# A change to a kernel

A Trainium2 kernel in raw Bass. Each change is traced through the code before it is run; then its result is given, and at the end why.

## The inputs

The reference program's inputs, by name, type and shape:

~~~text
x: float32 [6250, 256]
src: int32 [106250]
dst: int32 [106250]
edge_weight: float32 [106250]
L0_gnn_W: float32 [256, 256]
L0_gnn_att_src: float32 [4, 64]
L0_gnn_att_dst: float32 [4, 64]
L0_gnn_bias: float32 [256]
L0_mix_Wqkv: float32 [256, 768]
L0_mix_Wproj: float32 [256, 256]
L0_mix_bproj: float32 [256]
L0_mix_ln_g: float32 [256]
L0_mix_ln_b: float32 [256]
L0_mix_Wg1: float32 [256, 64]
L0_mix_bg1: float32 [64]
L0_mix_Wg2: float32 [64, 256]
L0_mix_bg2: float32 [256]
L0_ffn_attention_mask: float32 [8, 1, 1, 512]
L0_ffn_wr: float32 [256, 1]
L0_ffn_br: float32 [1]
L0_ffn_w1: float32 [256, 1024]
L0_ffn_b1: float32 [1024]
L0_ffn_w2: float32 [1024, 256]
L0_ffn_b2: float32 [256]
~~~

## The kernel

This version passes the check below. Parts that the changes do not touch are left out, as marked.

~~~python
from contextlib import ExitStack
import numpy as np
import concourse.bass as bass
from concourse import mybir
F32 = mybir.dt.float32
BF16 = mybir.dt.bfloat16
I32 = mybir.dt.int32
ALU = mybir.AluOpType
ACT = mybir.ActivationFunctionType
AX_X = mybir.AxisListType.X
RMAX = bass.bass_isa.ReduceOp.max
RADD = bass.bass_isa.ReduceOp.add
P = 128
# ... lines 14 to 25 left out
GI = 4
TI = TG * GI
GE = TG * P
IE = TI * P
# ... lines 30 to 34 left out
LAG_MERGE, LAG_SUM, LAG_FF1, LAG_FF2 = 6, 7, 8, 9
def sweep(eng, lo, hi, peel, rest, body, n=2):
# ... lines 37 to 53 left out
def gps_layer(nc, x, src, dst, W, att_src, att_dst, gnn_bias, Wqkv, Wproj, bproj, ln_g, ln_b, Wg1, bg1, Wg2, bg2,
              wr, br, w1, b1, w2, b2, out, n_nodes):
    NT = x.shape[0] // P
    NI = src.shape[0] // IE
    NG = NI * GI
    KEEP = n_nodes // 2 - 1
    ROWS = NT * P + P
    XC = NT // 7
    with ExitStack() as ctx:
# ... lines 63 to 65 left out
        def S(name):
            if name not in named:
                named[name] = ctx.enter_context(nc.semaphore(name))
            return named[name]
        bank = [ctx.enter_context(nc.psum_tensor(f"bank{n}", [P, 512], F32)) for n in range(8)]
# ... lines 71 to 84 left out
        hotT = sb("hotT", [P, IE], BF16)
        ident = sb("ident", [P, P])
        ones = sb("ones", [P, P])
        iota_row = sb("iota_row", [P, P])
        iota_col = sb("iota_col", [P, 1])
# ... lines 90 to 124 left out
        wts = sb("wts", [P, NT])
# ... lines 126 to 150 left out
        flat_ring = ring[:, :, :].rearrange("p a b -> p (a b)")
# ... lines 152 to 161 left out
        V = nc.vector
        A = nc.scalar
        T = nc.tensor
        def chain(eng, name):
            count = [0]
            def then(ins):
                count[0] += 1
                ins.then_inc(S(name), 1)
            def settle():
                eng.wait_ge(S(name), count[0])
            return then, settle
        with nc.Block() as block:
# ... lines 174 to 200 left out
            def _(sp):
                sp.dma_start(ed_i[:, 0:IE], src.rearrange("(k e) -> k e", e=IE)).then_inc(S("edges_in"), 16)
                sp.dma_start(ed_i[:, IE:2 * IE], dst.rearrange("(k e) -> k e", e=IE)).then_inc(S("edges_in"), 16)
                for o, i in wide:
                    sp.dma_start(o, i).then_inc(S("weights_in"), 16)
                with nc.allow_non_contiguous_dma(reason="small columns"):
                    for o, i in columns:
                        sp.dma_start(o, i).then_inc(S("weights_in"), 16)
                for n in range(7):
                    sp.dma_start(big[:, n * XC:(n + 1) * XC, :],
                                 x.rearrange("(t p) c -> p t c", p=P)[:, n * XC:(n + 1) * XC, :]).then_inc(S(f"x{n}_in"), 16)
                sp.wait_ge(S("breaks_made"), 1)
                for h in range(HEADS):
                    sp.dma_start(brk_d[:, :, h, :], br_f.rearrange("k (g e) -> k g e", g=GI)).then_inc(S("lists_out"), 16)
                sp.wait_ge(S("dloc_made"), 1)
                sp.dma_start(dloc_d, dl_b).then_inc(S("lists_out"), 16)
                sp.wait_ge(S("zeroed"), 1)
                sp.dma_start(adst_d[NT * P:ROWS, :], zero[:, 0:SPLIT // 2].bitcast(BF16)).then_inc(S("zeros_out"), 16)
                sp.wait_ge(S("weights_in"), n_weights)
            @block.gpsimd
            def _(pool):
                pool.iota(iota_i[:, :], pattern=[[1, P]], base=0, channel_multiplier=0).then_inc(S("pool_made"), 1)
                pool.iota(iota_ci[:, :], pattern=[[0, 1]], base=0, channel_multiplier=1).then_inc(S("pool_made"), 1)
# ... lines 224 to 262 left out
            def _(dve):
# ... lines 264 to 271 left out
                V.tensor_scalar(ident[:, :], iota_row[:, :], iota_col[:, 0:1], None, ALU.is_equal).then_inc(S("ident_made"), 1)
# ... lines 273 to 283 left out
                V.tensor_copy(dl_b.rearrange("k (g j p) -> k g j p", g=GI, j=TG), dl_f.rearrange("k (g p j) -> k g j p", g=GI, j=TG)).then_inc(S("dloc_made"), 1)
# ... lines 285 to 354 left out
            def _(act):
                for n in range(2):
                    act.wait_ge(S("root_asked"), n + 1)
                    e = xs[:, 0, 192:192 + NT]
                    A.activation(e, e, ACT.Sqrt).then_inc(S("root_made"), 1)
            @block.tensor
            def _(pe):
                pe.wait_ge(S("ident_made"), 1)
                pe.wait_ge(S("lists_made"), 1)
                for n, lists in enumerate((ed_f[:, 0:IE], dl_f, br_f)):
                    for half in range(2):
                        if n:
                            pe.wait_ge(S("lists_copied"), 2 * n - 1 + half)
                        for q in range(8 * half, 8 * half + 8):
                            at = lists.rearrange("k (g p j) -> k g p j", g=GI, j=TG)[:, q // TG, :, q % TG]
                            mm = T.transpose(bank[2 + half][:, (q % 8) * NI:(q % 8 + 1) * NI], at, ident[0:NI, 0:NI])
                        mm.then_inc(S("lists_turned"), 1)
                pe.wait_ge(S("lnb_spread"), CT)
                for t in range(CT):
                    mm = T.matmul(bank[0][:, 0:GH], sc[:, 0, t * P:(t + 1) * P], wa_s[:, t, C + 2 * HEADS:WA],
                                  start=(t == 0), stop=(t == CT - 1))
                mm.then_inc(S("lnb_used"), 1)
        gate_cols = slice(C + 2 * HEADS, WA)
        feat = parts[:, :, :, :].rearrange("p u a b -> p u (a b)")
        with nc.Block() as block:
            @block.sync
            def _(sp):
                def clear(t):
                    sp.dma_start(parts_d[:, bass.ds(t * P, P), :].rearrange("n p c -> p n c"),
                                 zero[:, 0:SW].unsqueeze(1).to_broadcast([P, 2, SW])).then_inc(S("zeros_out"), 16)
# ... lines 385 to 401 left out
            @block.vector
            def _(dve):
                def first(i, u):
                    if not known_below(i, 2):
                        dve.wait_ge(S("turned"), i - 1)
                    V.tensor_scalar(xs[:, u, :], big[:, bass.ds(i, 1), :].rearrange("p a c -> p (a c)"),
                                    mean[:, bass.ds(i, 1)], rstd[:, bass.ds(i, 1)], ALU.subtract,
# ... lines 409 to 436 left out
                def body(i, u):
                    if not isinstance(i, int) or i + 1 < NT:
                        second(i + 1, 1 - u)
                    if not isinstance(i, int) or i + 2 < NT:
# ... lines 441 to 449 left out
            @block.scalar
            def _(act):
                def keep_turned(i, u):
                    act.wait_ge(S("turn_copied"), i + 1)
                    A.activation(xnT[:, bass.ds(i, 1), :].rearrange("p a c -> p (a c)"), sa[:, u, :],
                                 ACT.Copy).then_inc(S("xnT_kept"), 1)
                def body(i, u):
                    if not isinstance(i, int) or i + 1 < NT:
                        keep_turned(i + 1, 1 - u)
                    act.wait_ge(S("keys_done"), i + 1)
                    A.activation(big[:, bass.ds(i, 1), :].rearrange("p a c -> p (a c)"), bank[4 + u][:, 0:C],
                                 ACT.Identity, bias=padneg[:, bass.ds(i, 1)]).then_inc(S("keys_kept"), 1)
                    act.wait_ge(S("hid_asked"), i + 1)
                    if not known_below(i, 2):
                        act.wait_ge(S("hid_turned"), i - 1)
                    A.activation(sd[:, u, 0:GH], sc[:, u, 0:GH], ACT.Gelu).then_inc(S("hid_made"), 1)
                keep_turned(0, 0)
                sweep(act, 0, NT, 4, 3, body)
            @block.tensor
            def _(pe):
                def turn(i, u):
# ... lines 471 to 473 left out
                    for t in range(CT):
                        mm = T.transpose(bank[u][:, t * P:(t + 1) * P], xs[:, u, t * P:(t + 1) * P], ident[:, :])
                    mm.then_inc(S("turned"), 1)
                def products(i, u):
# ... lines 478 to 480 left out
                    for t in range(CT):
                        mm = T.matmul(bank[2 + u][:, 0:WA], sa[:, u, t * P:(t + 1) * P], wa_s[:, t, :],
# ... lines 483 to 486 left out
                    for t in range(CT):
                        mm = T.matmul(bank[4 + u][:, 0:C], sa[:, u, t * P:(t + 1) * P], wk_s[:, t, :],
                                      start=(t == 0), stop=(t == CT - 1))
                    mm.then_inc(S("keys_done"), 1)
                def hidden(i, u):
# ... lines 492 to 494 left out
                    T.matmul(bank[6 + u][0:GH, 0:P], sd[:, u, 0:GH], ident[:, :], start=True, stop=True).then_inc(S("hid_turned"), 1)
                def body(i, u):
                    if not isinstance(i, int) or i + 1 < NT:
# ... lines 498 to 514 left out
        with nc.Block() as block:
            @block.gpsimd
            def _(pool):
                pool.partition_all_reduce(cmax, rmax, P, RMAX).then_inc(S("cmax_made"), 1)
                pool.wait_ge(S("order_checked"), 1)
                then, settle = chain(pool, "pool3")
                then(pool.partition_all_reduce(bad[:, 3:4], bad[:, 2:3], P, RADD))
                settle()
                then(pool.tensor_scalar(bad[0:1, 0:1], bad[0:1, 3:4], 1.0, None, ALU.min))
                settle()
                then(pool.tensor_copy(bad_i[:, :], bad[0:1, 0:1]))
                then(pool.tensor_scalar(g_tmp, g_first, -1.0, float(NT * P), ALU.mult, ALU.add))
                settle()
                then(pool.tensor_scalar(g_tmp, g_tmp, bad[0:1, 0:1], None, ALU.mult))
                settle()
                then(pool.tensor_tensor(g_tmp, g_tmp, g_first, ALU.add))
                settle()
                then(pool.tensor_copy(write_i[:, :], g_tmp))
                settle()
            @block.sync
            def _(sp):
                sp.wait_ge(S("adst_split"), 3)
                with nc.allow_non_contiguous_dma(reason="small rows"):
                    sp.dma_start(adst_d[0:NT * P, :].rearrange("(t p) c -> p t c", p=P), adst_p[:, :, :]
                                 ).then_inc(S("adst_out"), 16)
                sp.wait_ge(S("adst_out"), 16)
                sp.wait_ge(S("zeros_out"), 16 * (NT + 2))
            @block.vector
            def _(dve):
                then, settle = chain(dve, "dve3")
                for u in range(2):
                    V.tensor_copy(idx[:, u, :], srcT[:, u, :]).then_inc(S("idx_made"), 1)
                then(V.tensor_reduce(bad[0:NI, 0:1], rises, AX_X, ALU.add))
                then(V.tensor_reduce(bad[0:1, 1:2], g_viol, AX_X, ALU.add))
                settle()
                V.tensor_tensor(bad[:, 2:3], bad[:, 0:1], bad[:, 1:2], ALU.add).then_inc(S("order_checked"), 1)
                then(V.scalar_tensor_tensor(less_mean[:, :], mean[:, :], -1.0, rstd[:, :], ALU.mult, ALU.mult))
                for n in range(3):
                    part = adst_p[:, :, n * HEADS:(n + 1) * HEADS]
                    V.tensor_copy(part, adst_s[:, :, :]).then_inc(S("adst_split"), 1)
                    if n < 2:
                        dve.wait_ge(S("adst_split"), n + 1)
                        then(V.tensor_tensor(adst_s[:, :, :], adst_s[:, :, :], part, ALU.subtract))
                        settle()
# ... lines 559 to 562 left out
        def every_tile(eng, body):
            with eng.If(eng.value_load(bad_i[0:1, 0:1], min_val=0, max_val=1) > 0):
                body(0)
                with eng.Fori(1, NI * TI) as i:
                    body(i)
        with nc.Block() as block:
            @block.sync
            def _(sp):
                def body(i):
                    if not known_below(i, 1):
                        sp.wait_ge(S("gen_put"), 16 * i)
                    with nc.allow_non_contiguous_dma(reason="a column of indices"):
                        for n, a in enumerate((src, dst)):
                            sp.dma_start(gen_i[:, n:n + 1], a.rearrange("(t p) -> t p", p=P)[bass.ds(i, 1), :]
                                         .rearrange("a p -> p a")).then_inc(S("gen_in"), 16)
                every_tile(sp, body)
            @block.gpsimd
            def _(pool):
                def body(i):
                    made, put, new = number(pool, i + 1), number(pool, 16 * i), number(pool, i + 1)
                    pool.wait_ge(S("idx_made"), 2)
                    pool.wait_ge(S("gen_clamped"), made)
                    if not known_below(i, 1):
                        pool.wait_ge(S("gen_put"), put)
                    for to, table, n in ((g_rows[:, 0:AW], feat_d, 0), (g_dst, adst_d, 2), (g_held, part_d[0], 2)):
                        pool.indirect_dma_start(out=to, out_offset=None, in_=table,
                                                in_offset=bass.IndirectOffsetOnAxis(ap=gen_i[:, n:n + 1], axis=0)
                                                ).then_inc(S("gen_rows"), 16)
                    pool.wait_ge(S("idx_made"), 2)
                    pool.wait_ge(S("gen_new"), new)
                    pool.indirect_dma_start(out=part_d[0], out_offset=bass.IndirectOffsetOnAxis(ap=gen_i[:, 2:3], axis=0),
                                            in_=g_new, in_offset=None).then_inc(S("gen_put"), 16)
                every_tile(pool, body)
            @block.tensor
            def _(pe):
                def body(i):
                    pe.wait_ge(S("gen_spread"), 5 * i + 1)
                    T.matmul(bank[0][:, 0:P], g_spread[:, 0, :], ident[:, :], start=True, stop=True
                             ).then_inc(S("gen_turned"), 1)
                    pe.wait_ge(S("gen_spread"), 5 * i + 5)
                    for h in range(HEADS):
                        mm = T.matmul(bank[1][:, h * P:(h + 1) * P], g_spread[:, h, :], ident[:, :], start=True, stop=True)
                    mm.then_inc(S("gen_turned"), 1)
                    pe.wait_ge(S("gen_scaled"), 2 * i + 2)
                    T.matmul(bank[2][:, 0:AW], g_same, g_rows[:, 0:AW], start=True, stop=True).then_inc(S("gen_summed"), 1)
                every_tile(pe, body)
            @block.scalar
            def _(act):
                def body(i):
                    act.wait_ge(S("gen_asked"), 2 * i + 2)
                    A.activation(m[:, 32:40], m[:, 24:32], ACT.Exp).then_inc(S("gen_exp"), 1)
                every_tile(act, body)
            @block.vector
            def _(dve):
                steps_of_tile = [0]
                def body(i):
                    count = [0]
                    def then(ins):
                        count[0] += 1
                        ins.then_inc(S("gen_dve"), 1)
                    def settle():
                        dve.wait_ge(S("gen_dve"), steps_of_tile[0] * i + count[0])
# ... lines 625 to 627 left out
                    then(V.tensor_scalar(m[:, 0:1], m[:, 0:1], float(ROWS - 1), None, ALU.min))
                    settle()
                    V.tensor_copy(gen_i[:, 2:3], m[:, 0:1]).then_inc(S("gen_clamped"), 1)
                    V.tensor_scalar(g_spread[:, 0, :], ones[:, :], m[:, 0:1], None, ALU.mult).then_inc(S("gen_spread"), 1)
                    dve.wait_ge(S("gen_turned"), 2 * i + 1)
                    then(V.tensor_scalar(g_same, bank[0][:, 0:P], m[:, 0:1], None, ALU.is_equal))
                    settle()
                    then(V.tensor_scalar(g_pen, g_same, 1.0, BIG, ALU.subtract, ALU.mult))
                    dve.wait_ge(S("gen_rows"), 48 * i + 48)
                    then(V.tensor_reduce(m[:, 4:8], g_dst.rearrange("p (n h) -> p h n", n=3), AX_X, ALU.add))
# ... lines 638 to 642 left out
                    for h in range(HEADS):
                        V.tensor_scalar(g_spread[:, h, :], ones[:, :], m[:, 4 + h:5 + h], None, ALU.mult
                                        ).then_inc(S("gen_spread"), 1)
                    dve.wait_ge(S("gen_turned"), 2 * i + 2)
                    then(V.tensor_tensor(g_max, bank[1][:, :].rearrange("p (h n) -> p h n", h=HEADS),
                                         g_pen.unsqueeze(1).to_broadcast([P, HEADS, P]), ALU.add))
                    then(V.tensor_scalar(m[:, 12:13], g_held[:, SW - 1:SW], 1.0, BIG, ALU.subtract, ALU.mult))
                    settle()
                    then(V.tensor_reduce(m[:, 8:12], g_max, AX_X, ALU.max))
# ... lines 652 to 655 left out
                    V.tensor_tensor(m[:, 24:28], m[:, 16:20], m[:, 20:24], ALU.subtract).then_inc(S("gen_asked"), 1)
                    V.tensor_tensor(m[:, 28:32], m[:, 4:8], m[:, 20:24], ALU.subtract).then_inc(S("gen_asked"), 1)
# ... lines 658 to 660 left out
                    V.tensor_tensor(feats, feats, m[:, 36:40].unsqueeze(2).to_broadcast([P, HEADS, HD]), ALU.mult
                                    ).then_inc(S("gen_scaled"), 1)
                    then(V.tensor_tensor(g_new[:, 0:C].rearrange("p (h d) -> p h d", h=HEADS),
                                         g_held[:, 0:C].rearrange("p (h d) -> p h d", h=HEADS),
                                         m[:, 32:36].unsqueeze(2).to_broadcast([P, HEADS, HD]), ALU.mult))
# ... lines 666 to 673 left out
        bk_e, bk_t, bk_m, bk_o = bank[0], bank[1], bank[4], bank[5]
        MCOL = TI * SPLIT
        slot = [slice(u * TI, (u + 1) * TI) for u in range(2)]
        def tile(a, i):
            return a[:, bass.ds(i, 1), :].rearrange("p a c -> p (a c)")
        def by_head(a):
            return a.rearrange("p (h d) -> p h d", h=HEADS)
        def steps(eng, parts_of_body):
# ... lines 682 to 688 stand in the diff
            loop_to = NI - 2 - NI % 2
            with eng.Fori(loop_from // 2, loop_to // 2) as half:
                for u in range(2):
                    body(half * 2 + u, u)
            for k in range(loop_to, NT + LAG_FF2):
                body(k, k % 2)
        CHUNKS = [(0, 12)] + [(n, n + 4) for n in range(12, 44, 4)] + [(44, NT)]
# ... lines 696 to 707 stand in the diff
                def fill(k, u):
                    for g in range(GI):
                        made, used = number(pool, k + 1), None
                        if not known_below(k, 2):
                            used = number(pool, GI * (k - 2) + g + 1)
                        pool.wait_ge(S("idx_made"), 2)
                        if g == 0:
                            pool.wait_ge(S("idx_made"), made)
                        if used is not None:
# ... lines 717 to 722 stand in the diff
                    return sp.value_load(base_i[0:1, bass.ds(k * GI + g, 1)], min_val=0, max_val=n_nodes - 1)
                def prefetch(k, u):
                    if not known_below(k, 1):
                        sp.wait_ge(S("hotT_made"), k)
                    sp.dma_start(dlb[:, :], dloc_d[bass.ds(k, 1), :].to_broadcast([P, IE])).then_inc(S("dlb_in"), 16)
                    first = [base(k, g) for g in range(GI)]
                    if not known_below(k, 2):
                        sp.wait_ge(S("scores_done"), k - 1)
                    for g in range(GI):
# ... lines 732 to 742 left out
                def windows(k, u):
                    for g in range(GI):
                        first = sp.value_load(write_i[0:1, bass.ds(k * GI + g, 1)], min_val=0, max_val=NT * P)
                        sp.wait_ge(S("sums_kept"), GI * k + g + 1)
# ... lines 747 to 750 left out
                def load_node(i, u):
                    upto = i + LAG_MERGE - 1
                    upto = number(sp, 32 * (min(upto, NI) if isinstance(i, int) else upto))
# ... lines 754 to 773 left out
                def context(k, u):
                    lo, hi = CHUNKS[k]
                    sweep(sp, lo + 4 if lo else 0, min(hi + 4, NT), 0 if lo else 4, 0, load_again, n=4)
# ... lines 777 to 784 left out
                steps(sp, [CONTEXT_A(context), MERGE(load_node), (0, NI - 1, ahead), WINDOWS(windows), CONTEXT_B(context),
                           (0, NI - 1, breaks_ahead)])
            @block.vector
            def _(dve):
                keys = lambda i: big[:, bass.ds(i, 1), :].rearrange("p a c -> p (a c)")
                def less(i):
                    V.tensor_tensor(keys(i), keys(i), cmax, ALU.subtract).then_inc(S("keys_less"), 1)
                def context_tile(i, u):
                    if not isinstance(i, int) or i + 2 < NT:
# ... lines 794 to 798 left out
                def context(k, u):
                    lo, hi = CHUNKS[k]
                    sweep(dve, lo, hi, 2 if lo == 0 else 0, 3 if hi == NT else 0, context_tile)
                def fold(k, u):
                    then, settle = chain(dve, "dve_fold")
# ... lines 804 to 831 left out
                def one_hots(k, u):
                    dve.wait_ge(S("dlb_in"), 16 * k + 16)
                    if not known_below(k, 1):
                        dve.wait_ge(S("scores_done"), k)
                    V.tensor_scalar(hotT[:, :], dlb[:, :], iota_col[:, 0:1], None, ALU.is_equal
                                    ).then_inc(S("hotT_made"), 1)
                def hots_ahead(k, u):
                    one_hots(k + 1, 1 - u)
                def edge_hot(k, g):
                    if not known_below(k, 1):
                        dve.wait_ge(S("sums_done"), GI * (k - 1) + g + 1)
                    tiles = slice(g * TG, (g + 1) * TG)
                    V.tensor_tensor(hot[:, tiles, :], iota_row[:, :].unsqueeze(1).to_broadcast([P, TG, P]),
                                    dlocT[:, bass.ds(k, 1), tiles].rearrange("p a q -> p (a q)").unsqueeze(2)
                                    .to_broadcast([P, TG, P]), ALU.is_equal).then_inc(S("hot_made"), 1)
                def edge_hots(k, u):
                    for g in range(GI):
                        edge_hot(k, g)
                def merge_weights(i, u):
                    m = mg[:, u, :]
                    dve.wait_ge(S(f"node_in{u}"), 24 * (i - u) + 48)
                    V.tensor_scalar(m[:, 0:2], parts[:, u, :, SW - 1], 1.0, BIG, ALU.subtract, ALU.mult
                                    ).then_inc(S("merge_steps"), 1)
                    dve.wait_ge(S("merge_steps"), 8 * i + 1)
                    V.tensor_tensor(m[:, 2:10].rearrange("p (n h) -> p n h", n=2), parts[:, u, :, C + HEADS:C + 2 * HEADS],
                                    m[:, 0:2].unsqueeze(2).to_broadcast([P, 2, HEADS]), ALU.add).then_inc(S("merge_steps"), 1)
# ... lines 858 to 860 left out
                    V.tensor_tensor(m[:, 14:22].rearrange("p (n h) -> p n h", n=2),
                                    m[:, 2:10].rearrange("p (n h) -> p n h", n=2),
                                    m[:, 10:14].unsqueeze(1).to_broadcast([P, 2, HEADS]), ALU.subtract
                                    ).then_inc(S("merge_asked"), 1)
                def scores(k, u):
                    to = lk[:, u, :, :].rearrange("p j x -> p (j x)")
                    dve.wait_ge(S("scores_done"), k + 1)
                    V.tensor_reduce(to.rearrange("p (q h) -> p q h", h=HEADS),
                                    bk_e[:, 0:MCOL].rearrange("p (q n h) -> p q h n", n=3, h=HEADS), AX_X, ALU.add
                                    ).then_inc(S("dst_summed"), 1)
                    for g in range(GI):
                        dve.wait_ge(S(f"rows_in{u}{g}"), 32 * (k - u) + 64)
                    if not (isinstance(k, int) and k + 2 >= NI):
# ... lines 874 to 878 left out
                    four = lk[:, u, :, :].rearrange("p j (g h) -> p j g h", g=GI)
                    V.tensor_tensor(four, four, ring[:, slot[u], C:C + HEADS].rearrange("p (g j) h -> p j g h", g=GI),
# ... lines 881 to 893 left out
                def differences(k, u):
# ... lines 895 to 897 left out
                    V.tensor_tensor(diff[:, :, :].rearrange("p j x -> p (j x)"),
                                    lk[:, u, :, :].rearrange("p j x -> p (j x)"), bk_e[:, MCOL:MCOL + TG * TI],
                                    ALU.subtract).then_inc(S("diff_made"), 1)
                    last = lastT[:, bass.ds(k, 1), :].rearrange("p a q -> p (a q)")
                    V.tensor_tensor(ring[:, slot[u], C + HEADS:C + 2 * HEADS].rearrange("p (g j) h -> p j g h", g=GI),
                                    bk_e[:, MCOL:MCOL + TG * TI].rearrange("p (j g h) -> p j g h", j=TG, g=GI),
                                    last.rearrange("p (g j) -> p j g", g=GI).unsqueeze(3)
                                    .to_broadcast([P, TG, GI, HEADS]), ALU.mult).then_inc(S("maxcol_made"), 1)
# ... lines 906 to 908 left out
                def messages(k, u):
                    dve.wait_ge(S("ex_made"), k + 1)
                    for g in range(GI):
                        rows = ring[:, u * TI + g * TG:u * TI + (g + 1) * TG, :]
                        feats = rows[:, :, 0:C].rearrange("p q (h d) -> p q h d", h=HEADS)
                        V.tensor_tensor(feats, feats, rows[:, :, C:C + HEADS].unsqueeze(3)
                                        .to_broadcast([P, TG, HEADS, HD]), ALU.mult).then_inc(S("scaled"), 1)
                def merge(i, u):
# ... lines 917 to 924 left out
                    V.scalar_tensor_tensor(m[:, 42:46], m[:, 38:42], 0.0, m[:, 38:42], ALU.is_equal, ALU.add
# ... lines 926 to 929 left out
                    V.tensor_tensor(two(m[:, 50:58]), two(m[:, 22:30]), m[:, 46:50].unsqueeze(1)
                                    .to_broadcast([P, 2, HEADS]), ALU.mult).then_inc(S("merge_steps"), 1)
                    dve.wait_ge(S("merge_steps"), 8 * i + 8)
                    for n, to in enumerate((sa[:, u, :], parts[:, u, 1, 0:C])):
                        V.tensor_tensor(by_head(to), by_head(parts[:, u, n, 0:C]),
                                        m[:, 50 + 4 * n:54 + 4 * n].unsqueeze(2).to_broadcast([P, HEADS, HD]), ALU.mult
# ... lines 936 to 940 left out
                def normed(i, u):
# ... lines 942 to 944 left out
                    V.tensor_scalar(xn2, sd[:, u, :], bn[:, u, 6:7], bn[:, u, 9:10], ALU.subtract, ALU.mult
                                    ).then_inc(S("xn2_made"), 1)
                    dve.wait_ge(S("xn2_made"), i + 1)
                    if not known_below(i, 1):
                        dve.wait_ge(S("routed"), i)
# ... lines 950 to 953 left out
                    V.tensor_tensor(wts[:, bass.ds(i, 1)], mg[:, u, 60:61], padneg[:, bass.ds(i, 1)], ALU.add
                                    ).then_inc(S("routed"), 1)
                def sums(i, u):
# ... lines 957 to 962 left out
                    dve.wait_ge(S("gnn_added"), i + 1)
                    V.tensor_tensor(sd[:, u, :], sd[:, u, :], xs[:, u, :], ALU.add).then_inc(S("x1_made"), 1)
                    dve.wait_ge(S("x1_made"), i + 1)
                    V.bn_stats(bn[:, u, 0:6], sd[:, u, :]).then_inc(S("bn_made"), 1)
                    dve.wait_ge(S("idx_made"), 2)
                    dve.wait_ge(S("bn_made"), i + 1)
                    V.bn_aggr(bn[:, u, 6:8], bn[:, u, 0:6]).then_inc(S("var_made"), 1)
                V.memset(exp_sum, 0.0).then_inc(S("exp_zeroed"), 1)
# ... lines 971 to 981 stand in the diff
                    act.wait_ge(S("keys_less"), i + 1)
                    keys = big[:, bass.ds(i, 1), :].rearrange("p a c -> p (a c)")
                    A.activation(keys, keys, ACT.Exp).then_inc(S("keys_exp"), 1)
                    if not isinstance(i, int) or i + 1 < NT:
                        renorm(i + 1, (u + 1) % 4)
                def renorm(i, u):
                    if not known_below(i, 2):
# ... lines 989 to 992 left out
                def context(k, u):
                    lo, hi = CHUNKS[k]
                    sweep(act, lo, hi, 4 if lo == 0 else 0, 1 if hi == NT else 0, context_tile, n=4)
                def exps(k, u):
                    act.wait_ge(S("diff_made"), k + 1)
                    A.activation(ring[:, slot[u], C:C + HEADS].rearrange("p (g j) h -> p j g h", g=GI),
                                 diff[:, :, :].rearrange("p j (g h) -> p j g h", g=GI), ACT.Exp).then_inc(S("ex_made"), 1)
# ... lines 1000 to 1007 left out
                def keep_one(k, g):
                    act.wait_ge(S("sums_done"), GI * k + g + 1)
                    if not (known_below(k, 1) and g < 2):
                        act.wait_ge(S(f"window_out{g % 2}"), 16 * (2 * k + g // 2))
                    A.activation(wout[:, g % 2, :], bank[2 + g % 2][:, 0:SW], ACT.Copy).then_inc(S("sums_kept"), 1)
                def keep_first(k, u):
                    keep_one(k, 0)
                def keep_others(k, u):
                    for g in range(1, GI):
# ... lines 1017 to 1040 left out
                context(0, 0)
                steps(act, [CONTEXT_A(context), FF1(inverse_root), WINDOWS(keep_first), MERGE(merge_exp), WINDOWS(keep_others),
                            MERGE(gates), FF1(keep_turned), CONTEXT_B(context), EDGES(exps), FF1(hidden)])
            @block.tensor
            def _(pe):
                def context_tile(i, u):
                    pe.wait_ge(S("keys_exp"), i + 1)
                    pe.wait_ge(S("renormed"), i + 1)
                    s, e = known_below(i, 1), isinstance(i, int) and i == NT - 1
                    for t in range(CT):
                        mm = T.matmul(bank[4 + t][:, 0:C], sc[:, u, t * P:(t + 1) * P],
                                      big[:, bass.ds(i, 1), :].rearrange("p a c -> p (a c)"), start=s, stop=e)
                    mm.then_inc(S("context_added"), 1)
                def context(k, u):
                    lo, hi = CHUNKS[k]
                    sweep(pe, lo, hi, 2 if lo == 0 else 0, 2 if hi == NT else 0, context_tile)
                def fold(k, u):
                    pe.wait_ge(S("exp_added"), NT)
                    T.matmul(bank[6][0:1, 0:C], ones[:, 0:1], exp_sum, start=True, stop=True).then_inc(S("exp_summed"), 1)
                    pe.wait_ge(S("totals_kept"), 1 + CT)
                    for t in range(CT):
                        mm = T.matmul(bank[7][:, t:t + 1], totals[:, t * P:(t + 1) * P], ones[0:1, 0:1], start=True, stop=True)
                    mm.then_inc(S("sums_turned"), 1)
                    pe.wait_ge(S("wqv_in"), 32)
                    for t in range(CT):
                        for c in range(CT):
                            mm = T.matmul(bank[6][:, t * P:(t + 1) * P], sc[:, c, t * P:(t + 1) * P],
                                          feat[:, c, t * P:(t + 1) * P], start=(c == 0), stop=(c == CT - 1))
                        mm.then_inc(S("context_made"), 1)
                    for t in range(CT):
                        for c in range(CT):
                            mm = T.transpose(bank[4 + t][:, c * P:(c + 1) * P], wq_s[:, c, t * P:(t + 1) * P], ident[:, :])
# ... lines 1073 to 1075 left out
                    for c in range(CT):
                        for t in range(CT):
                            mm = T.matmul(bank[7][:, c * C + t * P:c * C + (t + 1) * P], sa[:, t, c * P:(c + 1) * P],
                                          xs[:, 0, t * P:(t + 1) * P], start=True, stop=True)
                    mm.then_inc(S("folded"), 1)
                def mixer(i, u):
# ... lines 1082 to 1085 left out
                    for t in range(CT):
                        for c in range(CT):
                            mm = T.matmul(bk_m[:, t * P:(t + 1) * P], wqc_s[:, c, t * P:(t + 1) * P],
# ... lines 1089 to 1094 left out
                    for t in range(CT):
                        mm = T.matmul(bk_m[:, C + t * P:C + (t + 1) * P], wg2_s[:, t * P:(t + 1) * P], hidT[:, u, :],
                                      start=True, stop=True)
                    mm.then_inc(S("gate_done"), 1)
                def scores(k, u):
# ... lines 1100 to 1103 left out
                    for g in range(GI):
                        for j in range(TG):
                            q = j * GI + g
                            mm = T.matmul(bk_e[:, q * SPLIT:(q + 1) * SPLIT], hotT[:, (g * TG + j) * P:(g * TG + j + 1) * P],
                                          stat[:, u, g, :], start=True, stop=True)
                    mm.then_inc(S("scores_done"), 1)
                def turn_scores(k, u):
                    pe.wait_ge(S("leaky_made"), k + 1)
                    if isinstance(k, int) and k <= LAG_SUM:
# ... lines 1113 to 1116 left out
                    for j in range(TG):
                        mm = T.transpose(bk_t[0:TI, :].rearrange("r (e j) -> r j e", j=TG)[:, j, :], lk[:, u, j, :],
                                         ident[:, :])
                    mm.then_inc(S("scores_turned"), 1)
                def turn_maxima(k, u):
                    pe.wait_ge(S("max_made"), k + 1)
                    for j in range(TG):
                        mm = T.matmul(bk_e[:, MCOL + j * TI:MCOL + (j + 1) * TI],
# ... lines 1125 to 1127 left out
                def ff2(i, u):
# ... lines 1129 to 1131 left out
                    for m in range(FT):
                        mm = T.matmul(bk_o[:, 0:C], hT[:, m, :], w2_s[:, m, :], start=(m == 0), stop=(m == FT - 1))
# ... lines 1134 to 1140 left out
                def window_sums(k, u, groups):
                    for g in groups:
                        pe.wait_ge(S("hot_made"), GI * k + g + 1)
                        pe.wait_ge(S("scaled"), GI * k + g + 1)
                        if not (known_below(k, 1) and g < 2):
                            pe.wait_ge(S("sums_kept"), GI * k + g - 1)
                        for j in range(TG):
                            q = u * TI + g * TG + j
                            mm = T.matmul(bank[2 + g % 2][:, 0:SW], hot[:, g * TG + j, :], ring[:, q, 0:SW],
                                          start=(j == 0), stop=(j == TG - 1))
                        mm.then_inc(S("sums_done"), 1)
                def project(i, u):
# ... lines 1153 to 1155 left out
                    if not (isinstance(i, int) and i + LAG_SUM >= NI):
                        pe.wait_ge(S("forth_made"), i + LAG_SUM + 1)
                    for t in range(CT):
                        mm = T.matmul(bk_t[:, 0:C], sc[:, u, t * P:(t + 1) * P], wproj_s[:, t, :],
                                      start=(t == 0), stop=(t == CT - 1))
                    mm.then_inc(S("proj_done"), 1)
                def turn_normed(i, u):
# ... lines 1163 to 1165 left out
                    for t in range(CT):
                        mm = T.transpose(bank[7][:, t * P:(t + 1) * P], xn2[:, t * P:(t + 1) * P], ident[:, :])
                    mm.then_inc(S("xn2_turned"), 1)
                def ff1(i, u):
                    pe.wait_ge(S("xn2T_kept"), i + 1)
                    for m in range(FT):
                        if m % 4 == 0 and not known_below(i, 1):
                            pe.wait_ge(S("gelu_made"), FT * (i - 1) + m + 4)
                        for t in range(CT):
# ... lines 1175 to 1276 stand in the diff
            @block.sync
            def _(sp):
                to = out.rearrange("(t p) c -> p t c", p=P)
                for n in range(7):
                    sp.wait_ge(S("result_made"), (n + 1) * XC)
                    sp.dma_start(to[:, n * XC:(n + 1) * XC, :], xnT[:, n * XC:(n + 1) * XC, :]).then_inc(S("result_out"), 16)
                sp.wait_ge(S("result_out"), 16 * 7)
_INS = ["x", "src", "dst", "L0_gnn_W", "L0_gnn_att_src", "L0_gnn_att_dst", "L0_gnn_bias", "L0_mix_Wqkv",
# ... lines 1285 to 1307 left out
~~~

## The check

Each version is built for the chip and then run in the instruction-level simulator with its race detector on. The run must end, and the outputs must be finite and agree with the reference within bounds. A version can fail by a data race, a semaphore race, a deadlock, NaN or inf, wrong values, a read of memory that it has not written, or a refusal by the build. The simulator fills memory that was never written with NaN and refuses most reads of bytes that still belong to an earlier tile. The race detector takes semaphore waits and drains, with what follows from them, as order. Queue order serves between TensorE's matmuls and transposes, except in the row-tile case below; on another engine it does not order a compute instruction's write after an earlier compute instruction's read, whatever the distance. It also counts as data races, when nothing orders them, two engines on one PSUM bank and 32-partition quadrant, reads included; two matmuls from different row tiles of one tiling mode into one bank and quadrant; and two Pool instructions in which different Q7 cores both read or both write the same 16 partitions, the cores being counted from each operand's start partition. A wait on an engine's compute instruction covers its earlier compute instructions. Most reads of SBUF or PSUM bytes last written under another tensor's name are refused, padding included.

## Change 1, to the kernel above

~~~diff
--- before.py
+++ after.py
@@ -682,7 +682,7 @@
             loop_from = LAG_FF2 + 2 + (LAG_FF2 % 2)
             def body(k, u):
                 for lo, hi, f in parts_of_body:
-                    if (lo <= k < hi) if isinstance(k, int) else hi > loop_from:
+                    if lo <= (k if isinstance(k, int) else loop_from) < hi:
                         f(k - lo, (u - lo) % 2)
             for k in range(loop_from):
                 body(k, k % 2)
@@ -696,12 +696,26 @@
         CONTEXT_A = lambda f: (0, 5, lambda k, u: f(2 * k + 1, u))
         CONTEXT_B = lambda f: (0, 4, lambda k, u: f(2 * k + 2, u))
         FOLD = lambda f: (5, 6, f)
+        ROUNDS = 8
+        SEARCH = [lambda f, k=NT + LAG_FF1 - 1 + n: (k, k + 1, f) for n in range(2)]
+        DIGITS = [0, 2, ROUNDS]
         EDGES = lambda f: (0, NI, f)
         WINDOWS = lambda f: (1, NI + 1, f)
         MERGE = lambda f: (LAG_MERGE, NT + LAG_MERGE, f)
         SUM = lambda f: (LAG_SUM, NT + LAG_SUM, f)
         FF1 = lambda f: (LAG_FF1, NT + LAG_FF1, f)
         FF2 = lambda f: (LAG_FF2, NT + LAG_FF2, f)
+        tail = flat_ring[:, 0:64 * P].rearrange("p (a b) -> p a b", b=P)
+        lower, jtab = tail[:, 0, :], tail[:, 1, 0:15].bitcast(I32)
+        v_s = tail[:, 2, 0:NT]
+        cmp_s = tail[:, 4:12, :].rearrange("p a b -> p (a b)")[:, 0:15 * NT].rearrange("p (j t) -> p j t", j=15)
+        cand = tail[:, 12, 0:15]
+        cnt = tail[:, 13, 0:15]
+        one = lambda n: tail[:, 14, n:n + 1]
+        t_bits, sign, want, dig, more, thr, need = (one(n) for n in range(7))
+        dig_i = one(8)
+        eq_s, gt_s, pre_s, off_s, sel_s = (tail[:, 16 + n, 0:NT] for n in range(5))
+        tot_s = tail[:, 21, 0:NT]
         with nc.Block() as block:
             @block.gpsimd
             def _(pool):
@@ -717,6 +731,9 @@
                             pool.wait_ge(S("sums_done"), used)
                         gather(pool, u, g)
                 steps(pool, [EDGES(fill)])
+                pool.wait_ge(S("scores_done"), NI)
+                pool.iota(hotT[:, 0:30].bitcast(I32), pattern=[[1, 15]], base=1, channel_multiplier=0
+                          ).then_inc(S("digits_made"), 1)
             @block.sync
             def _(sp):
                 def base(k, g):
@@ -971,11 +988,83 @@
                 dve.wait_ge(S("exp_zeroed"), 1)
                 less(0)
                 less(1)
+                then, settle = chain(dve, "dve5")
+                n_counts = [0]
+                def total():
+                    settle()
+                    V.tensor_copy(off_s[:, 0:1], cnt[:, 0:1]).then_inc(S("counted"), 1)
+                    n_counts[0] += 1
+                    dve.wait_ge(S("totalled"), n_counts[0])
+                    return bank[(n_counts[0] - 1) % 2]
+                def find_sign(k, u):
+                    dve.wait_ge(S("sums_done"), GI * NI)
+                    dve.wait_ge(S("routed"), NT)
+                    then(V.tensor_scalar(lower, iota_row[:, :], iota_col[:, 0:1], None, ALU.is_gt))
+                    then(V.memset(cnt, 0.0))
+                    settle()
+                    then(V.tensor_scalar(sel_s, wts[:, :], 0.0, 0.0, ALU.is_ge, ALU.add, accum_out=cnt[:, 0:1]))
+                    b = total()
+                    then(V.tensor_scalar(dig, b[:, 0:1], float(KEEP), None, ALU.is_ge))
+                    settle()
+                    then(V.tensor_scalar(sign, dig, 2.0, -1.0, ALU.mult, ALU.add))
+                    then(V.tensor_scalar(want, dig, float(2 * KEEP - NT * P - 1), float(NT * P + 1 - KEEP), ALU.mult, ALU.add))
+                    settle()
+                    then(V.tensor_scalar(v_s, wts[:, :], sign, None, ALU.mult))
+                    then(V.memset(t_bits, 0.0))
+                    dve.wait_ge(S("digits_made"), 1)
+                def find_digits(lo, hi):
+                    for r in range(lo, hi):
+                        shift = 28 - 4 * r
+                        J = 7 if r == 0 else 15
+                        settle()
+                        then(V.tensor_scalar(jtab, hotT[:, 0:30].bitcast(I32), shift, None, ALU.logical_shift_left))
+                        settle()
+                        then(V.tensor_tensor(cand[:, 0:J].bitcast(I32), jtab[:, 0:J], t_bits.bitcast(I32).to_broadcast([P, J]),
+                                             ALU.bitwise_or))
+                        settle()
+                        then(V.tensor_tensor(cmp_s[:, 0:J, :], v_s.unsqueeze(1).to_broadcast([P, J, NT]),
+                                             cand[:, 0:J].unsqueeze(2).to_broadcast([P, J, NT]), ALU.is_ge))
+                        settle()
+                        then(V.tensor_reduce(cnt[:, 0:J], cmp_s[:, 0:J, :], AX_X, ALU.add))
+                        b = total()
+                        then(V.tensor_scalar(sel_s[:, 0:J], b[:, 0:J], want, 0.0, ALU.is_ge, ALU.add, accum_out=dig))
+                        settle()
+                        then(V.tensor_scalar(dig_i.bitcast(I32), dig, float(1 << shift), None, ALU.mult))
+                        settle()
+                        then(V.tensor_tensor(t_bits.bitcast(I32), t_bits.bitcast(I32), dig_i.bitcast(I32), ALU.bitwise_or))
+                def select(k, u):
+                    settle()
+                    then(V.tensor_tensor(thr, t_bits, sign, ALU.mult))
+                    settle()
+                    then(V.tensor_scalar(gt_s, wts[:, :], thr, 0.0, ALU.is_gt, ALU.add, accum_out=cnt[:, 0:1]))
+                    V.tensor_scalar(eq_s, wts[:, :], thr, None, ALU.is_equal).then_inc(S("ties_made"), 1)
+                    b = total()
+                    then(V.tensor_scalar(need, b[:, 0:1], -1.0, float(KEEP), ALU.mult, ALU.add))
+                    dve.wait_ge(S("ties_counted"), 1)
+                    then(V.tensor_copy(tot_s, bank[3][:, 0:NT]))
+                    then(V.memset(sel_s, 0.0))
+                    settle()
+                    then(V.tensor_tensor_scan(pre_s, tot_s, sel_s, 0.0, ALU.add, ALU.add))
+                    settle()
+                    then(V.tensor_tensor(pre_s, pre_s, tot_s, ALU.subtract))
+                    settle()
+                    then(V.tensor_tensor(pre_s, pre_s, bank[2][:, 0:NT], ALU.add))
+                    settle()
+                    then(V.tensor_scalar(pre_s, pre_s, need, None, ALU.is_lt))
+                    settle()
+                    then(V.tensor_tensor(pre_s, pre_s, eq_s, ALU.mult))
+                    settle()
+                    then(V.tensor_tensor(sel_s, pre_s, gt_s, ALU.add))
+                    settle()
+                    then(V.tensor_tensor(sel_s, sel_s, wts[:, :], ALU.mult))
+                    settle()
                 one_hots(0, 0)
                 context(0, 0)
                 steps(dve, [CONTEXT_A(context), WINDOWS(messages), SUM(products), EDGES(scores), MERGE(merge_weights), FF1(normed),
                             MERGE(merge), EDGES(maxima), CONTEXT_B(context), EDGES(edge_hots), FF2(outputs), EDGES(differences),
-                            (0, NI - 1, hots_ahead), SUM(sums), FOLD(fold)])
+                            (0, NI - 1, hots_ahead), SUM(sums), FOLD(fold),
+                            SEARCH[0](find_sign), *(SEARCH[n](lambda k, u, n=n: find_digits(DIGITS[n], DIGITS[n + 1]))
+                                                    for n in range(2)), SEARCH[1](select)])
             @block.scalar
             def _(act):
                 def context_tile(i, u):
@@ -1175,102 +1264,23 @@
                             mm = T.matmul(bank[6 + m // 4][:, (m % 4) * P:(m % 4 + 1) * P], w1_s[:, t, m * P:(m + 1) * P],
                                           xn2T[:, t * P:(t + 1) * P], start=(t == 0), stop=(t == CT - 1))
                         mm.then_inc(S("ff1_done"), 1)
+                def totals_of(lo, hi):
+                    for n in range(lo, hi):
+                        pe.wait_ge(S("counted"), n + 1)
+                        T.matmul(bank[n % 2][:, 0:15], ones[:, :], cnt, start=True, stop=True).then_inc(S("totalled"), 1)
+                def ties(k, u):
+                    pe.wait_ge(S("ties_made"), 1)
+                    pe.wait_ge(S("sums_kept"), GI * NI)
+                    T.matmul(bank[2][:, 0:NT], lower, eq_s, start=True, stop=True)
+                    T.matmul(bank[3][:, 0:NT], ones[:, :], eq_s, start=True, stop=True).then_inc(S("ties_counted"), 1)
                 context(0, 0)
                 steps(pe, [CONTEXT_A(context), EDGES(scores), WINDOWS(first_sums), MERGE(mixer), WINDOWS(other_sums), EDGES(turn_scores),
-                           CONTEXT_B(context), FF2(ff2), FF1(turn_normed), EDGES(turn_maxima), SUM(project), FF1(ff1), FOLD(fold)])
-        ROUNDS = 8
-        tail = flat_ring[:, 0:64 * P].rearrange("p (a b) -> p a b", b=P)
-        lower, jtab = tail[:, 0, :], tail[:, 1, 0:15].bitcast(I32)
-        v_s = tail[:, 2, 0:NT]
-        cmp_s = tail[:, 4:12, :].rearrange("p a b -> p (a b)")[:, 0:15 * NT].rearrange("p (j t) -> p j t", j=15)
-        cand = tail[:, 12, 0:15]
-        cnt = tail[:, 13, 0:15]
-        one = lambda n: tail[:, 14, n:n + 1]
-        t_bits, sign, want, dig, more, thr, need = (one(n) for n in range(7))
-        dig_i = one(8)
-        eq_s, gt_s, pre_s, off_s, sel_s = (tail[:, 16 + n, 0:NT] for n in range(5))
-        tot_s = tail[:, 21, 0:NT]
-        n_steps = ROUNDS + 2
+                           CONTEXT_B(context), FF2(ff2), FF1(turn_normed), EDGES(turn_maxima), SUM(project), FF1(ff1), FOLD(fold),
+                           SEARCH[0](lambda k, u: totals_of(0, 1 + DIGITS[1])),
+                           SEARCH[1](lambda k, u: totals_of(1 + DIGITS[1], ROUNDS + 2)), SEARCH[1](ties)])
         with nc.Block() as block:
-            @block.gpsimd
-            def _(pool):
-                pool.iota(hotT[:, 0:30].bitcast(I32), pattern=[[1, 15]], base=1, channel_multiplier=0
-                          ).then_inc(S("digits_made"), 1)
-            @block.tensor
-            def _(pe):
-                for n in range(n_steps):
-                    pe.wait_ge(S("counted"), n + 1)
-                    T.matmul(bank[n % 2][:, 0:15], ones[:, :], cnt, start=True, stop=True).then_inc(S("totalled"), 1)
-                pe.wait_ge(S("ties_made"), 1)
-                T.matmul(bank[2][:, 0:NT], lower, eq_s, start=True, stop=True)
-                T.matmul(bank[3][:, 0:NT], ones[:, :], eq_s, start=True, stop=True).then_inc(S("ties_counted"), 1)
             @block.vector
             def _(dve):
-                then, settle = chain(dve, "dve5")
-                n_counts = [0]
-                def total():
-                    settle()
-                    V.tensor_copy(off_s[:, 0:1], cnt[:, 0:1]).then_inc(S("counted"), 1)
-                    n_counts[0] += 1
-                    dve.wait_ge(S("totalled"), n_counts[0])
-                    return bank[(n_counts[0] - 1) % 2]
-                then(V.tensor_scalar(lower, iota_row[:, :], iota_col[:, 0:1], None, ALU.is_gt))
-                then(V.memset(cnt, 0.0))
-                settle()
-                then(V.tensor_scalar(sel_s, wts[:, :], 0.0, 0.0, ALU.is_ge, ALU.add, accum_out=cnt[:, 0:1]))
-                b = total()
-                then(V.tensor_scalar(dig, b[:, 0:1], float(KEEP), None, ALU.is_ge))
-                settle()
-                then(V.tensor_scalar(sign, dig, 2.0, -1.0, ALU.mult, ALU.add))
-                then(V.tensor_scalar(want, dig, float(2 * KEEP - NT * P - 1), float(NT * P + 1 - KEEP), ALU.mult, ALU.add))
-                settle()
-                then(V.tensor_scalar(v_s, wts[:, :], sign, None, ALU.mult))
-                then(V.memset(t_bits, 0.0))
-                dve.wait_ge(S("digits_made"), 1)
-                for r in range(ROUNDS):
-                    shift = 28 - 4 * r
-                    J = 7 if r == 0 else 15
-                    settle()
-                    then(V.tensor_scalar(jtab, hotT[:, 0:30].bitcast(I32), shift, None, ALU.logical_shift_left))
-                    settle()
-                    then(V.tensor_tensor(cand[:, 0:J].bitcast(I32), jtab[:, 0:J], t_bits.bitcast(I32).to_broadcast([P, J]),
-                                         ALU.bitwise_or))
-                    settle()
-                    then(V.tensor_tensor(cmp_s[:, 0:J, :], v_s.unsqueeze(1).to_broadcast([P, J, NT]),
-                                         cand[:, 0:J].unsqueeze(2).to_broadcast([P, J, NT]), ALU.is_ge))
-                    settle()
-                    then(V.tensor_reduce(cnt[:, 0:J], cmp_s[:, 0:J, :], AX_X, ALU.add))
-                    b = total()
-                    then(V.tensor_scalar(sel_s[:, 0:J], b[:, 0:J], want, 0.0, ALU.is_ge, ALU.add, accum_out=dig))
-                    settle()
-                    then(V.tensor_scalar(dig_i.bitcast(I32), dig, float(1 << shift), None, ALU.mult))
-                    settle()
-                    then(V.tensor_tensor(t_bits.bitcast(I32), t_bits.bitcast(I32), dig_i.bitcast(I32), ALU.bitwise_or))
-                settle()
-                then(V.tensor_tensor(thr, t_bits, sign, ALU.mult))
-                settle()
-                then(V.tensor_scalar(gt_s, wts[:, :], thr, 0.0, ALU.is_gt, ALU.add, accum_out=cnt[:, 0:1]))
-                V.tensor_scalar(eq_s, wts[:, :], thr, None, ALU.is_equal).then_inc(S("ties_made"), 1)
-                b = total()
-                then(V.tensor_scalar(need, b[:, 0:1], -1.0, float(KEEP), ALU.mult, ALU.add))
-                dve.wait_ge(S("ties_counted"), 1)
-                then(V.tensor_copy(tot_s, bank[3][:, 0:NT]))
-                then(V.memset(sel_s, 0.0))
-                settle()
-                then(V.tensor_tensor_scan(pre_s, tot_s, sel_s, 0.0, ALU.add, ALU.add))
-                settle()
-                then(V.tensor_tensor(pre_s, pre_s, tot_s, ALU.subtract))
-                settle()
-                then(V.tensor_tensor(pre_s, pre_s, bank[2][:, 0:NT], ALU.add))
-                settle()
-                then(V.tensor_scalar(pre_s, pre_s, need, None, ALU.is_lt))
-                settle()
-                then(V.tensor_tensor(pre_s, pre_s, eq_s, ALU.mult))
-                settle()
-                then(V.tensor_tensor(sel_s, pre_s, gt_s, ALU.add))
-                settle()
-                then(V.tensor_tensor(sel_s, sel_s, wts[:, :], ALU.mult))
-                settle()
                 for t in range(NT):
                     V.scalar_tensor_tensor(xnT[:, t, :], big[:, t, :], sel_s[:, t:t + 1], xnT[:, t, :], ALU.mult, ALU.add
                                            ).then_inc(S("result_made"), 1)
~~~

### Trace

1. The hunks in order.
- `steps`: the part test becomes `lo <= (k if isinstance(k, int) else loop_from) < hi`.
- Before the large block: `ROUNDS` and the `tail` views of `flat_ring` move up, and `SEARCH` and `DIGITS` are new.
- Pool: an `iota` into `hotT` after `steps`, behind `scores_done` at NI.
- DVE: `find_sign`, `find_digits` and `select` become step parts. They use chain `dve5`, ring bytes, `cnt`, banks 0 to 3, `counted`, `totalled`, `ties_made` and `digits_made`.
- PE: `totals_of` writes banks 0 and 1, and `ties` writes banks 2 and 3 behind `sums_kept`.
- The last block loses its Pool and PE parts and keeps the `result_made` loop on DVE and the output DMAs.

2. The part test. `LAG_FF2` is 9, so `loop_from` = 9 + 2 + 1 = 12. Every old part that ran in the loop has `lo` at most 9, so adding `lo <= 12` drops none of them. `FOLD` has `hi` 6 and stays out, as before. SEARCH has `lo` NT+7 and NT+8. Under the old test its large `hi` would have put it into the loop, and the new test keeps it out. The final Python range runs to NT+LAG_FF2-1 = NT+8, so each SEARCH part is traced exactly once with an integer k. The Python counters `n_counts` and `count` are therefore exact.

3. Lambdas. `lambda f, k=NT + LAG_FF1 - 1 + n: (k, k + 1, f)` binds k early: NT+7 for n=0, NT+8 for n=1. `lambda k, u, n=n: find_digits(DIGITS[n], DIGITS[n + 1])` is called with two arguments and gives rounds 0..1, then 2..7. Order on DVE: at NT+7 `find_sign` then digits(0,2), at NT+8 digits(2,8) then `select`. That is the old sequence cut into pieces.

4. Counts. DVE posts `counted` once in `find_sign`, 8 times in the digits and once in `select`, 10 in all. PE runs `totals_of(0, 3)` at NT+7 and `totals_of(3, 10)` at NT+8. At NT+7 DVE needs 1 + 2 = 3 totals, which matches. The third total is n=2 in bank 0, and `bank[(n_counts[0] - 1) % 2]` gives bank 0.

5. Could the engines block each other? At NT+7 DVE runs `normed` for i = NT-1, `outputs` for NT-2, then the search. PE runs `ff2` for NT-2, `turn_normed` and `ff1` for NT-1, then totals. `ff1` waits for `xn2T_kept` from ACT, which rests on `turn_normed` and on DVE's `normed`; both precede the search on their queues. The `gelu_made` wait in `ff1` names tile NT-2, issued by ACT one step earlier. At NT+8 PE runs `ff2` for NT-1 before its totals, and DVE runs `outputs` before its digits. `ties` follows `totals_of`; DVE posts `ties_made` before the tenth `counted` and waits for `ties_counted` after the tenth `totalled`. No cycle appears.

6. Do the waits of `find_sign` come true? `routed` at NT is posted by `normed` of tile NT-1, earlier in the same DVE step. `sums_done` at GI*NI comes from PE's windows at k = NI. `load_node` uses `min(upto, NI)` with upto = i + 5, so the last node tile can ask for at most NT+4 windows; as it needs all the edges, NI is at most about NT+4. That lies before NT+7. Satisfied.

7. Ring bytes. `tail` covers the first 8192 floats per partition, which the gathers, `exps`, `differences` and `messages` write and PE's `window_sums` reads. PE waits for `scaled` before each window. DVE waits for `sums_done` at GI*NI before its first tail write, `lower`. That wait covers PE's reads, and through `scaled` and `ex_made` DVE's and ACT's earlier accesses and the gathers behind `rows_in`. This matters because DVE queue order alone does not cover a write after a read. Could an FF buffer lie under these bytes in the left-out aliases? FF1 and FF2 run from k = 8 and 9 while the ring is in use up to k = NI, so a per-tile FF buffer there would already have broken the passing kernel.

8. `hotT`. Pool waits for `scores_done` at NI, so PE's last read is over, and DVE's last `one_hots` precedes that through the `hotT_made` dependency of the scores (its wait line is left out). `hots_ahead` stops at k = NI-2, writing index NI-1, so nothing later overwrites the digits. DVE waits for `digits_made` before `jtab` reads them. The name is the same, so no stale-name read arises. An iota into SBUF is legal on Pool.

9. PSUM banks 0 and 1. `bk_e` is last read by DVE for edges, long before. `bk_t` is written by `project` at k up to NT+6; ACT's list holds no SUM part, while DVE's holds `products` and `sums`, so the reader of the projection is on DVE, whose exact lines are left out. Total n=1 waits for `counted` 2, which follows every DVE read of step NT+6. Neither `ff2` (bank 5), `turn_normed` (bank 7) nor `ff1` (6 and 7) touches these banks, so the overlap at the tail stays apart. The Trainium skill's PSUM page calls for guarding by bank and quadrant. Between totals, DVE's read of a bank is settled before its next `counted`, so a later matmul into that bank is ordered.

10. Banks 2 and 3. ACT's `keep_one` reads them; `ties` waits for `sums_kept` at GI*NI, the last copy. DVE reads them after `ties_counted`, which is on the second of the two matmuls; the skill's TensorE page gives in-order completion of matmuls, so the first is covered. PE's `lower` and `eq_s` come before `ties_made` on DVE.

11. Search-internal hazards. Splitting could drop a settle at a seam. `find_digits` opens each round with `settle()`, and `select` opens with one. `cnt` is rewritten only after `totalled`, so PE's read and the copy into `off_s` are done. `dig`, `dig_i` and `t_bits` are each settled between uses. `outputs` runs between the two digit groups and touches none of the tail by step 7.

12. `wts`. All columns are written by `normed`; `routed` at NT guards the read. A change of `wts` inside `outputs` would matter, as the search now precedes the last one, but its lines are left out; the printed write in `normed` already forms the final weight with `padneg`.

13. The last block. `select` ends with `settle()`, so `sel_s` is complete before the block ends. The remaining loop reads `sel_s`, `big` and `xnT` behind the block boundary, in the same state as before. `result_made` still has one producer. No removed wait is left without its counterpart.

14. Weighing. No fault is found. The riskiest new accesses are the totals in bank 1 beside the projection, closed by `pe.wait_ge(S("counted"), n + 1)`, and the ring reuse, closed by `dve.wait_ge(S("sums_done"), GI * NI)`. The residual doubt lies in left-out lines. The forecast is a pass.

Verdict before the run: it passes the check (chance of passing: 85 in 100).

### Result

The version passed the check.

## Why change 1 passed

A near version deadlocked:

~~~text
DeadlockException: Deadlock detected!
simulate(): machine quiescent with 40 timeline(s) still parked — deadlock:
  Core 0: PE waits for DVE, DVE waits for PE.
  The program has branches, so an instruction said to be still to come may never run.
  Core 0: PE is stuck at I-9590 (Matmult, kernel.py:1271): counted (Sem244) is 0 and must be >= 1. DVE I-6215 (TensorCopy, k
~~~

From that version to this one:

~~~diff
--- before.py
+++ after.py
@@ -683,5 +683,5 @@
             def body(k, u):
                 for lo, hi, f in parts_of_body:
-                    if (lo <= k < hi) if isinstance(k, int) else hi > loop_from:
+                    if lo <= (k if isinstance(k, int) else loop_from) < hi:
                         f(k - lo, (u - lo) % 2)
             for k in range(loop_from):
@@ -698,6 +698,6 @@
         FOLD = lambda f: (5, 6, f)
         ROUNDS = 8
-        SEARCH = [lambda f, k=NT + LAG_FF1 - 1 + n: (k, k + 1, f) for n in range(3)]
-        DIGITS = [0, 2, 5, ROUNDS]
+        SEARCH = [lambda f, k=NT + LAG_FF1 - 1 + n: (k, k + 1, f) for n in range(2)]
+        DIGITS = [0, 2, ROUNDS]
         EDGES = lambda f: (0, NI, f)
         WINDOWS = lambda f: (1, NI + 1, f)
@@ -717,5 +717,4 @@
         eq_s, gt_s, pre_s, off_s, sel_s = (tail[:, 16 + n, 0:NT] for n in range(5))
         tot_s = tail[:, 21, 0:NT]
-        n_steps = ROUNDS + 2
         with nc.Block() as block:
             @block.gpsimd
@@ -1066,5 +1065,5 @@
                             (0, NI - 1, hots_ahead), SUM(sums), FOLD(fold),
                             SEARCH[0](find_sign), *(SEARCH[n](lambda k, u, n=n: find_digits(DIGITS[n], DIGITS[n + 1]))
-                                                    for n in range(3)), SEARCH[2](select)])
+                                                    for n in range(2)), SEARCH[1](select)])
             @block.scalar
             def _(act):
@@ -1279,6 +1278,5 @@
                            CONTEXT_B(context), FF2(ff2), FF1(turn_normed), EDGES(turn_maxima), SUM(project), FF1(ff1), FOLD(fold),
                            SEARCH[0](lambda k, u: totals_of(0, 1 + DIGITS[1])),
-                           SEARCH[1](lambda k, u: totals_of(1 + DIGITS[1], 1 + DIGITS[2])),
-                           SEARCH[2](lambda k, u: totals_of(1 + DIGITS[2], ROUNDS + 2)), SEARCH[2](ties)])
+                           SEARCH[1](lambda k, u: totals_of(1 + DIGITS[1], ROUNDS + 2)), SEARCH[1](ties)])
         with nc.Block() as block:
             @block.vector
~~~

The delicate place is the software pipeline. `steps` traces parts in Python and also inside `eng.Fori(...)`, where k is not an integer. The SEARCH parts have `lo` NT+7 and NT+8, and their `hi` is far above `loop_from` = 12. `if lo <= (k if isinstance(k, int) else loop_from) < hi:` keeps them out of the loop body, so each is traced once, at an integer k.

The near version tests only `hi > loop_from` there. Its SEARCH parts therefore enter the loop on DVE and PE. PE's `totals_of` then blocks on `pe.wait_ge(S("counted"), n + 1)` with n = 0, as the message says: `counted (Sem244) is 0 and must be >= 1`. DVE likely stands in `find_sign` at `dve.wait_ge(S("sums_done"), GI * NI)`, a count that PE, stuck in the loop, cannot reach. The cut message does not name that wait.

The near version also has a third part at NT+9, which `range(loop_to, NT + LAG_FF2)` never reaches; this version has two parts. That defect alone: not run.

The deciding rule comes from the code: a part must pass both bounds to be issued in the loop. The message shows the result.

On a chip. No chip run of this version is shown, and a pass in the simulator leaves that open.

The trace in hindsight. The forecast was right. Step 2 decided it: the old test "would have put it into the loop", and the near run shows that. The pass also bears out the cycle check of step 5 and the counts of step 4 (1 + 2 + 6 + 1 = 10).

Step 12 is false at "the search now precedes the last one": only `find_sign` and rounds 0 and 1 precede the last `outputs`; FF2 stands before SEARCH in the DVE list, so rounds 2 to 7 and `select` follow it, as step 11 says.

Steps 6, 7, 8, 9 and 12 rest partly on left-out lines or inference: the bound on NI, the FF aliases, the `hotT_made` wait, the reader of `bk_t`, and `outputs`. The pass settles those doubts for this simulator run.

To carry over. When a one-off part joins a pipeline that is traced both in Python and in a dynamic loop, check its lower and upper bounds against the loop's first step, and that the last Python step still reaches it.
